# A change to a kernel

A Trainium2 kernel in Tile for eight cores. Each change is traced through the code before it is run; then its result is given, and at the end why.

## The inputs

From the reference program:

~~~python
kernel_name = 'mk_seq_postln_d1_jaxref_r8_5fa99a'
~~~

The reference program's inputs, by name, type and shape, before any split over the cores:

~~~text
L0_attn_x: bfloat16 [8, 512, 128]
L0_attn_W_in: bfloat16 [512, 128]
L0_attn_conv_w: bfloat16 [256, 1, 4]
L0_attn_conv_b: bfloat16 [256]
L0_attn_W_xproj: bfloat16 [33, 256]
L0_attn_W_dt: bfloat16 [256, 1]
L0_attn_b_dt: bfloat16 [256]
L0_attn_A_log: bfloat16 [256, 16]
L0_attn_D: bfloat16 [256]
L0_attn_W_out: bfloat16 [128, 256]
L0_ffn_Wr: bfloat16 [128, 8]
L0_ffn_W1: bfloat16 [8, 128, 512]
L0_ffn_W2: bfloat16 [8, 512, 128]
~~~

## The kernel

This version passes the check below. Lines that stand in the diff are not repeated here, as marked.

~~~python
import concourse.bass as bass
from concourse import mybir
BF = mybir.dt.bfloat16
F32 = mybir.dt.float32
U32 = mybir.dt.uint32
Op = mybir.AluOpType
AF = mybir.ActivationFunctionType
P = 128
T = 512
# ... lines 10 to 25 stand in the diff
    x_in = ins["L0_attn_x"]
    out = outs[0]
    with tc.sbuf_pool(name="const", bufs=1) as cp, tc.sbuf_pool(name="work", bufs=2) as wp, \
            tc.tile_pool(name="dram", bufs=1, space=bass.MemoryType.DRAM) as dp, \
            tc.psum_pool(name="psd", bufs=3) as psd, tc.psum_pool(name="psy", bufs=1) as psy, \
            tc.psum_pool(name="psg", bufs=3) as psg, tc.manual_schedule():
        def gps(name="g"):
            return psg.tile([P, 512], F32, name=name, tag="g")
        def dps(name="d"):
# ... lines 35 to 58 stand in the diff
        V.memset(ones[:], 1.0)
        ident = cp.tile([P, P], BF, name="ident")
        G.affine_select(out=ident[:], in_=ones[:], compare_op=Op.is_equal, fill=0.0, base=0,
                        pattern=[[-1, P]], channel_multiplier=1)
        avg = cp.tile([P, P], BF, name="avg")
        V.memset(avg[:], 1.0 / P)
        iota8 = cp.tile([P, 8], F32, name="iota8")
        G.iota(iota8[:], pattern=[[1, 8]], base=0, channel_multiplier=0, allow_small_or_imprecise_dtypes=True)
        mhalf = cp.tile([P, 1], F32, name="mhalf")
        V.memset(mhalf[:], -0.5)
        xT = cp.tile([P, 3 + T], BF, name="xT")
        V.memset(xT[:, 0:3], 0.0)
        at = {}
        for g in range(4):
# ... lines 73 to 78 stand in the diff
        ps_x = gps("ps_xT")
# ... lines 80 to 131 stand in the diff
        bt = cp.tile([P, NT, NS], BF, name="bt")
        ps_bt = dps("ps_bt")
        for n in range(NT):
            for h in range(2):
                PE.matmul(ps_bt[:, n * NS:(n + 1) * NS], xc[:, h, n * P:(n + 1) * P], wxT[:, h, 1:17],
                          start=(h == 0), stop=(h == 1))
        V.tensor_copy(bt[:], ps_bt[:, :64].rearrange("p (n s) -> p n s", n=NT))
        ct = cp.tile([NS, T], BF, name="ct")
        ps_ct = dps("ps_ct")
# ... lines 141 to 146 stand in the diff
        for n in range(NT):
            c = cp.tile([P, NS, P], BF, name=f"cb{n}")
            SP.dma_start(out=c[:], in_=c_d[n].unsqueeze(0).broadcast_to([P, NS, P]))
            cb.append(c)
        w1 = cp.tile([P, 8, 512], BF, name="w1")
        SP.dma_start(out=w1[:], in_=ins["L0_ffn_W1"].rearrange("e d h -> d e h"))
        w2 = cp.tile([P, 8, 4, P], BF, name="w2")
        SP.dma_start(out=w2[:], in_=ins["L0_ffn_W2"].rearrange("e (p c) d -> p e c d", c=4))
        delta = cp.tile([P, 2, T], F32, name="delta")
        dx = cp.tile([P, 2, T], BF, name="dx")
        dxT = cp.tile([P, NT, 2, P], BF, name="dxT")
        for h in range(2):
            S.activation(delta[:, h, :], ps_dt[:], AF.Softplus, bias=bdt[:, h:h + 1], scale=wdf[:, h:h + 1])
        diagB = cp.tile([P, NT, NS, P], BF, name="diagB")
        def diag_b(n, g):
            s0, s1 = 4 * g, 4 * g + 4
# ... lines 163 to 336 stand in the diff
                PE.matmul(ys[n][:, h, :], dD[:, h, :], xc[:, h, n * P:(n + 1) * P],
# ... lines 338 to 379 stand in the diff
~~~

## The check

Each version is built for the chip and then run in the instruction-level simulator with its race detector on. The run must end, and the outputs must be finite and agree with the reference within bounds. A version can fail by a data race, a semaphore race, a deadlock, NaN or inf, wrong values, a read of memory that it has not written, or a refusal by the build. The simulator fills memory that was never written with NaN and refuses most reads of bytes that still belong to an earlier tile. Tile gives a tile its slot at its first write; tiles of one tag take their slots in the order in which the code first writes them, while other ready work may be reordered; a deadlock over slots is found when the kernel is built. The race detector takes semaphore waits and drains, with what follows from them, as order. Queue order serves between TensorE's matmuls and transposes, except in the row-tile case below; on another engine it does not order a compute instruction's write after an earlier compute instruction's read, whatever the distance. It also counts as data races, when nothing orders them, two engines on one PSUM bank and 32-partition quadrant, reads included; two matmuls from different row tiles of one tiling mode into one bank and quadrant; and two Pool instructions in which different Q7 cores both read or both write the same 16 partitions, the cores being counted from each operand's start partition. A wait on an engine's compute instruction covers its earlier compute instructions. Most reads of SBUF or PSUM bytes last written under another tensor's name are refused, padding included.

## Change 1, to the kernel above

~~~diff
--- before.py
+++ after.py
@@ -10,16 +10,92 @@
 NS = 16
 NT = 4
 EPS = 1e-5
-LAG = 3
-WARM = 20
+LAT = 200.0
+LAT_SAME = 127.0
+WARM = 27
+FILL = (3, 20, 28, 31)
+HC_V = {2, 6, 10, 14, 22, 31}
+X1_S = (True, True, False, False)
+RES_S = (True, True, True, False)
+BPOW = 0.0
 def input_shard_spec():
     return {"L0_attn_x": (("core_a", "core_b", "hbm"), None, None)}
 def bank_order():
-    first = [(0, 0), (1, 0)]
-    for q in range(2, 8):
-        first += [(q - 2, 1), (q, 0)]
-    first += [(6, 1), (7, 1)]
+    first = [(0, 0), (0, 1), (1, 0)]
+    for q in range(2, 6):
+        first += [(q, 0), (q - 1, 1)]
+    first += [(6, 0), (7, 0), (5, 1), (6, 1), (7, 1)]
     return first + [(q, 2) for q in range(8)] + [(q, 3) for q in range(8)]
+class Graph:
+    def __init__(self, pools, free):
+        self.tasks, self.pools, self.free = [], pools, dict(free)
+    def add(self, eng, dur, emit, deps=(), after=(), alloc=None, frees=None, ready=0.0, bias=0.0):
+        self.tasks.append(dict(eng=eng, dur=dur, emit=emit, deps=[d for d in deps if d is not None],
+                               after=[d for d in after if d is not None], alloc=alloc,
+                               frees=list(frees or ()), ready=ready, bias=bias))
+        return len(self.tasks) - 1
+    def order(self):
+        ts = self.tasks
+        n = len(ts)
+        succ = [[] for _ in range(n)]
+        for i, t in enumerate(ts):
+            for d in t["deps"]:
+                succ[d].append((i, LAT_SAME if ts[d]["eng"] == t["eng"] else LAT))
+            for d in t["after"]:
+                succ[d].append((i, 0))
+        level = [0.0] * n
+        for i in reversed(range(n)):
+            level[i] = ts[i]["dur"] + max([lat + level[j] for j, lat in succ[i]], default=0)
+        prio = [level[i] + ts[i]["bias"] for i in range(n)]
+        left = [len(t["deps"]) + len(t["after"]) for t in ts]
+        rdy = [t["ready"] for t in ts]
+        avail = {i for i in range(n) if not left[i]}
+        slots = {p: [0.0] * k for p, k in self.pools.items()}
+        start = [None] * n
+        line = {"hc": [i for i in range(n) if ts[i]["alloc"] == "hc"]}
+        while avail:
+            best = None
+            for i in avail:
+                t = ts[i]
+                r = max(rdy[i], self.free[t["eng"]])
+                if t["alloc"]:
+                    if not slots[t["alloc"]] or (t["alloc"] in line and line[t["alloc"]][0] != i):
+                        continue
+                    r = max(r, min(slots[t["alloc"]]))
+                if best is None or r < best:
+                    best = r
+            pick = None
+            for i in avail:
+                t = ts[i]
+                r = max(rdy[i], self.free[t["eng"]])
+                if t["alloc"]:
+                    if not slots[t["alloc"]] or (t["alloc"] in line and line[t["alloc"]][0] != i):
+                        continue
+                    r = max(r, min(slots[t["alloc"]]))
+                if r <= best and (pick is None or (prio[i], -i) > (prio[pick], -pick)):
+                    pick = i
+            t = ts[pick]
+            avail.discard(pick)
+            if t["alloc"]:
+                slots[t["alloc"]].remove(min(slots[t["alloc"]]))
+            start[pick] = best
+            if t["alloc"] in line:
+                line[t["alloc"]].pop(0)
+            end = best + t["dur"]
+            self.free[t["eng"]] = end
+            for p in t["frees"]:
+                slots[p].append(end + LAT)
+            for j, lat in succ[pick]:
+                rdy[j] = max(rdy[j], end + lat)
+                left[j] -= 1
+                if not left[j]:
+                    avail.add(j)
+        assert all(x is not None for x in start)
+        self.start = start
+        return sorted(range(n), key=lambda i: (start[i], i))
+    def emit(self):
+        for i in self.order():
+            self.tasks[i]["emit"]()
 def kernel(tc, ins, outs):
     nc = tc.nc
     V, S, G, PE, SP = nc.vector, nc.scalar, nc.gpsimd, nc.tensor, nc.sync
@@ -35,24 +111,24 @@
             return psd.tile([P, 512], F32, name=name, tag="db")
         x_tok = cp.tile([P, NT, P], BF, name="x_tok")
         SP.dma_start(out=x_tok[:], in_=x_in[0].rearrange("(p n) m -> p n m", n=NT))
+        alog = cp.tile([P, 2, NS], BF, name="alog")
+        S.dma_start(out=alog[:], in_=ins["L0_attn_A_log"].rearrange("(p h) s -> p h s", h=2))
+        cw = cp.tile([P, 2, 4], BF, name="cw")
+        SP.dma_start(out=cw[:], in_=ins["L0_attn_conv_w"].rearrange("(p h) o k -> p h (o k)", h=2))
         w_in = cp.tile([P, 2, 2, P], BF, name="w_in")
         S.dma_start(out=w_in[:], in_=ins["L0_attn_W_in"].rearrange("(z p h) m -> p z h m", z=2, h=2))
-        cw = cp.tile([P, 2, 4], BF, name="cw")
-        SP.dma_start(out=cw[:], in_=ins["L0_attn_conv_w"].rearrange("(p h) o k -> p h (o k)", h=2))
         wx = cp.tile([33, 2 * P], BF, name="wx")
-        S.dma_start(out=wx[:], in_=ins["L0_attn_W_xproj"][:, :])
-        alog = cp.tile([P, 2, NS], BF, name="alog")
-        SP.dma_start(out=alog[:], in_=ins["L0_attn_A_log"].rearrange("(p h) s -> p h s", h=2))
+        SP.dma_start(out=wx[:], in_=ins["L0_attn_W_xproj"][:, :])
         cbias = cp.tile([P, 2], BF, name="cbias")
         SP.dma_start(out=cbias[:], in_=ins["L0_attn_conv_b"].rearrange("(p h) -> p h", h=2))
         wdp = cp.tile([P, 2], BF, name="wdp")
         SP.dma_start(out=wdp[:], in_=ins["L0_attn_W_dt"].rearrange("(p h) o -> p (h o)", h=2))
         bdt = cp.tile([P, 2], BF, name="bdt")
         SP.dma_start(out=bdt[:], in_=ins["L0_attn_b_dt"].rearrange("(p h) -> p h", h=2))
+        wo = cp.tile([P, 2 * P], BF, name="wo")
+        SP.dma_start(out=wo[:], in_=ins["L0_attn_W_out"][:, :])
         dpar = cp.tile([P, 2], BF, name="dpar")
         SP.dma_start(out=dpar[:], in_=ins["L0_attn_D"].rearrange("(p h) -> p h", h=2))
-        wo = cp.tile([P, 2 * P], BF, name="wo")
-        SP.dma_start(out=wo[:], in_=ins["L0_attn_W_out"][:, :])
         wr = cp.tile([P, 8], BF, name="wr")
         SP.dma_start(out=wr[:], in_=ins["L0_ffn_Wr"][:, :])
         ones = cp.tile([P, P], BF, name="ones")
@@ -73,6 +149,8 @@
             for h in range(2):
                 at[h, g] = cp.tile([P, NT, 4, P], F32, name=f"a{h}{g}")
                 V.memset(at[h, g][:].rearrange("p n s t -> p (n s) t")[:, :, 0:1], 0.0)
+        nA = cp.tile([P, 2, NS], F32, name="nA")
+        S.activation(nA[:], alog[:], AF.Exp)
         warm = dps("warm")
         for _ in range(WARM):
             PE.matmul(warm[:, :P], ones[:], ones[:], start=True, stop=True)
@@ -80,52 +158,55 @@
         for n in range(NT):
             PE.matmul(ps_x[:].rearrange("p (t n) -> p n t", n=NT)[:, n, :], x_tok[:, n, :], ident[:],
                       start=True, stop=True)
-        V.tensor_copy(xT[:, 3:259], ps_x[:, :256])
-        S.copy(xT[:, 259:], ps_x[:, 256:])
-        dk = cp.tile([P, 2, 4, P], BF, name="dk")
-        G.affine_select(out=dk[:, 1], in_=cw[:, 1, :].unsqueeze(2).broadcast_to([P, 4, P]),
-                        compare_op=Op.is_equal, fill=0.0, base=0, pattern=[[0, 4], [-1, P]], channel_multiplier=1)
-        V.tensor_tensor(dk[:, 0], ident[:].unsqueeze(1).broadcast_to([P, 4, P]),
-                        cw[:, 0, :].unsqueeze(2).broadcast_to([P, 4, P]), Op.mult)
+        V.tensor_copy(xT[:, 3:], ps_x[:])
         wz = cp.tile([P, 2, P], BF, name="wz")
         ps_w = gps("ps_wz")
         for h in range(2):
             PE.matmul(ps_w[:, h * P:(h + 1) * P], w_in[:, 1, h, :], ident[:], start=True, stop=True)
+        tiny = cp.tile([P, 1], F32, name="tiny")
+        S.activation(tiny[:], mhalf[:], AF.Silu)
         S.copy(wz[:], ps_w[:, :256].rearrange("p (h d) -> p h d", h=2))
+        dk = cp.tile([P, 2, 4, P], BF, name="dk")
         wc = cp.tile([P, 2, 4, P], BF, name="wc")
         pw = [gps("ps_wc0"), dps("ps_wc1")]
         for h in (1, 0):
+            G.affine_select(out=dk[:, h], in_=cw[:, h, :].unsqueeze(2).broadcast_to([P, 4, P]),
+                            compare_op=Op.is_equal, fill=0.0, base=0, pattern=[[0, 4], [-1, P]], channel_multiplier=1)
             for k in range(4):
                 PE.matmul(pw[h][:, k * P:(k + 1) * P], w_in[:, 0, h, :], dk[:, h, k, :], start=True, stop=True)
         S.copy(wc[:, 1], pw[1][:].rearrange("p (k d) -> p k d", k=4))
         V.tensor_copy(wc[:, 0], pw[0][:].rearrange("p (k d) -> p k d", k=4))
-        nA = cp.tile([P, 2, NS], F32, name="nA")
-        S.activation(nA[:], alog[:], AF.Exp)
         xc = cp.tile([P, 2, T], BF, name="xc")
         sz = cp.tile([P, 2, T], BF, name="sz")
-        pz = [dps("ps_z0"), dps("ps_z1")]
+        pz = [gps("ps_z0"), gps("ps_z1")]
         for h in range(2):
             PE.matmul(pz[h][:], wz[:, h, :], xT[:, 3:], start=True, stop=True)
-        pc = [gps("ps_cv0"), gps("ps_cv1")]
+        pc = [gps("ps_cv0"), dps("ps_cv1")]
         for h in (1, 0):
             for k in range(4):
                 PE.matmul(pc[h][:], wc[:, h, k, :], xT[:, k:k + T], start=(k == 0), stop=(k == 3))
+        S.activation(sz[:, 0, :], pz[0][:], AF.Silu)
+        S.activation(sz[:, 1, :], pz[1][:], AF.Silu)
+        for h in (1, 0):
+            S.activation(xc[:, h, :], pc[h][:], AF.Silu, bias=cbias[:, h:h + 1])
+        V.tensor_scalar(nA[:], nA[:], -1.0, None, Op.mult)
         wxT = cp.tile([P, 2, 33], BF, name="wxT")
         wdt = cp.tile([P, 2, P], BF, name="wdt")
-        ps_wx = gps("ps_wx")
+        ps_wx = dps("ps_wx")
         wxv = wx[:].rearrange("j (d h) -> j h d", h=2)
         for h in range(2):
             PE.matmul(ps_wx[:, h * 33:(h + 1) * 33], wxv[:, h, :], ident[:33, :33], start=True, stop=True)
             PE.matmul(ps_wx[:, 128 + h * P:128 + (h + 1) * P], wxv[0:1, h, :], ones[0:1, :], start=True, stop=True)
+        V.tensor_copy(wdt[:], ps_wx[:, 128:384].rearrange("p (h d) -> p h d", h=2))
         V.tensor_copy(wxT[:], ps_wx[:, :66].rearrange("p (h d) -> p h d", h=2))
-        V.tensor_copy(wdt[:], ps_wx[:, 128:384].rearrange("p (h d) -> p h d", h=2))
         wdf = cp.tile([P, 2], F32, name="wdf")
         V.tensor_copy(wdf[:], wdp[:])
-        V.tensor_scalar(nA[:], nA[:], -1.0, None, Op.mult)
-        for h in range(2):
-            S.activation(sz[:, h, :], pz[h][:], AF.Silu)
-        for h in (1, 0):
-            S.activation(xc[:, h, :], pc[h][:], AF.Silu, bias=cbias[:, h:h + 1])
+        dD = cp.tile([P, 2, P], BF, name="dD")
+        idr = cp.tile([P, P + 8], BF, name="idr")
+        woT = cp.tile([P, 2, P + 8], BF, name="woT")
+        V.tensor_copy(idr[:, :P], ident[:])
+        for h in range(2):
+            V.tensor_scalar(dD[:, h, :], ident[:], dpar[:, h:h + 1], None, Op.mult)
         ps_dt = gps("ps_dt")
         for h in (1, 0):
             PE.matmul(ps_dt[:], wdt[:, h, :], xc[:, h, :], start=(h == 1), stop=(h == 0))
@@ -141,6 +222,14 @@
         for h in range(2):
             PE.matmul(ps_ct[:NS, :], wxT[:, h, 17:33], xc[:, h, :], start=(h == 0), stop=(h == 1))
         V.tensor_copy(ct[:], ps_ct[:NS, :])
+        ps_wo = gps("ps_wo")
+        wov = wo[:].rearrange("m (d h) -> m h d", h=2)
+        PE.matmul(ps_wo[:, 272:280], avg[:], wr[:], start=True, stop=True)
+        V.tensor_tensor(idr[:, P:], wr[:], ps_wo[:, 272:280], Op.subtract)
+        for h in range(2):
+            PE.matmul(ps_wo[:, h * 136:h * 136 + P], wov[:, h, :], ident[:], start=True, stop=True)
+            PE.matmul(ps_wo[:, h * 136 + P:(h + 1) * 136], wov[:, h, :], idr[:, P:], start=True, stop=True)
+        V.tensor_copy(woT[:], ps_wo[:, :272].rearrange("p (h d) -> p h d", h=2))
         c_d = dp.tile([NT, NS, P], BF, name="c_d")
         SP.dma_start(out=c_d[:].rearrange("n s t -> s n t"), in_=ct[:].rearrange("s (n t) -> s n t", n=NT))
         cb = []
@@ -163,174 +252,68 @@
             G.affine_select(out=diagB[:, n, s0:s1], in_=bt[:, n, s0:s1].unsqueeze(2).broadcast_to([P, 4, P]),
                             compare_op=Op.is_equal, fill=0.0, base=0,
                             pattern=[[0, 4], [-1, P]], channel_multiplier=1)
-        for g in range(2):
-            diag_b(0, g)
-            diag_b(1, g)
-        for n in range(NT):
+        a0 = cp.tile([P, NT, 8, 4], F32, name="a0")
+        res = cp.tile([P, NT, P], BF, name="res")
+        every = [cp.tile([P, 8, P], BF, name=f"every{n}") for n in range(NT)]
+        chs = [None] + [cp.tile([P, 8, 4], BF, name=f"ch{n}") for n in range(1, NT)]
+        y02 = psy.tile([P, 2, 2, P], F32, name="y02", tag="y02")
+        y13 = psy.tile([P, 2, 2, P], F32, name="y13", tag="y13")
+        ys = [y02[:, 0], y13[:, 0], y02[:, 1], y02[:, 0]]
+        pys = [y13[:, 1, n % 2, :] for n in range(NT)]
+        hts, dbs, hcs, dxps = {}, {}, {}, {}
+        st8 = [dict() for _ in range(NT)]
+        order = bank_order()
+        pos = {b: i for i, b in enumerate(order)}
+        gr = Graph(dict(g=3, db=3, hc=6), dict(V=20200.0, S=21290.0, G=18250.0, PE=20200.0, SP=0.0))
+        DX = 20000.0
+        def small(d, key, cols=1, dt=F32):
+            t = d[key] = wp.tile([P, cols], dt, name=key, tag=key, bufs=2 if cols > 8 else 3)
+            return t
+        def f_dx(n):
             t0 = n * P
             V.tensor_tensor(dx[:, :, t0:t0 + P], delta[:, :, t0:t0 + P], xc[:, :, t0:t0 + P], Op.mult)
-            ps = (gps if n % 2 else dps)("ps_dxT")
+        def f_dxt(n):
+            t0 = n * P
+            ps = dxps[n] = gps("ps_dxT")
             for h in range(2):
                 PE.matmul(ps[:, h * P:(h + 1) * P], dx[:, h, t0:t0 + P], ident[:], start=True, stop=True)
-            V.tensor_copy(dxT[:, n], ps[:, :256].rearrange("p (h d) -> p h d", h=2))
-        a0 = cp.tile([P, NT, 8, 4], F32, name="a0")
-        def exps(q, lo, hi):
+        def f_dxc(n):
+            V.tensor_copy(dxT[:, n], dxps[n][:, :256].rearrange("p (h d) -> p h d", h=2))
+        def f_a0(h):
+            G.tensor_tensor(a0[:].rearrange("p n (g h) s -> p n h g s", h=2)[:, :, h],
+                            delta[:, h, :].rearrange("p (n t) -> p n t", n=NT)[:, :, 0:1].unsqueeze(3).broadcast_to([P, NT, 4, 4]),
+                            nA[:, h, :].rearrange("p (g s) -> p g s", g=4).unsqueeze(1).broadcast_to([P, NT, 4, 4]), Op.mult)
+        def f_exps(q, lo, hi):
             h, g = q % 2, q // 2
             dv = delta[:, h, :].rearrange("p (n t) -> p n t", n=NT)[:, lo:hi, 1:]
             for s in range(4):
                 S.activation(at[h, g][:, lo:hi, s, 1:], dv, AF.Exp, scale=nA[:, h, 4 * g + s:4 * g + s + 1])
-        res = cp.tile([P, NT, P], BF, name="res")
-        every = [cp.tile([P, 8, P], BF, name=f"every{n}") for n in range(NT)]
-        hts = {}
-        chs = [None] + [cp.tile([P, 8, 4], BF, name=f"ch{n}") for n in range(1, NT)]
-        y02 = psy.tile([P, 2, 2, P], F32, name="y02", tag="y02")
-        y13 = psy.tile([P, 2, 2, P], F32, name="y13", tag="y13")
-        ys = [y02[:, 0], y13[:, 0], y02[:, 1], y13[:, 1]]
-        dD = cp.tile([P, 2, P], BF, name="dD")
-        idr = cp.tile([P, P + 8], BF, name="idr")
-        woT = cp.tile([P, 2, P + 8], BF, name="woT")
-        order = bank_order()
-        last = {n: max(i for i, b in enumerate(order) if b[1] == n) for n in range(NT)}
-        bg = {}
-        def at_step(k, f, *a):
-            bg.setdefault(k, []).append((f, a))
-        def epi_weights():
-            V.tensor_copy(idr[:, :P], ident[:])
-            ps = gps("ps_wo")
-            wov = wo[:].rearrange("m (d h) -> m h d", h=2)
-            PE.matmul(ps[:, 272:280], avg[:], wr[:], start=True, stop=True)
-            V.tensor_tensor(idr[:, P:], wr[:], ps[:, 272:280], Op.subtract)
-            for h in range(2):
-                PE.matmul(ps[:, h * 136:h * 136 + P], wov[:, h, :], ident[:], start=True, stop=True)
-                PE.matmul(ps[:, h * 136 + P:(h + 1) * 136], wov[:, h, :], idr[:, P:], start=True, stop=True)
-            V.tensor_copy(woT[:], ps[:, :272].rearrange("p (h d) -> p h d", h=2))
-        def rstd(src):
-            st = wp.tile([P, 6], F32, name="st", tag="st")
-            V.bn_stats(st[:], src)
-            mv = wp.tile([P, 2], F32, name="mv", tag="mv", bufs=4)
-            V.bn_aggr(mv[:], st[:])
-            ve = wp.tile([P, 1], F32, name="ve", tag="ve")
-            V.tensor_scalar(ve[:], mv[:, 1:2], EPS, None, Op.add)
-            rs = wp.tile([P, 1], F32, name="rs", tag="rs", bufs=4)
-            G.tensor_tensor(rs[:], ve[:], mhalf[:], Op.pow)
-            return mv, rs
-        st8 = [dict() for _ in range(NT)]
-        def e_gate(n):
-            d = st8[n]
-            t0 = n * P
-            yg = wp.tile([P, 2, P], BF, name="yg", tag="yg")
-            V.tensor_tensor(yg[:], ys[n], sz[:, :, t0:t0 + P], Op.mult)
-            r1 = d["r1"] = gps("r1")
-            PE.matmul(r1[:, :136], xT[:, 3 + t0:3 + t0 + P], idr[:], start=True, stop=False)
-            for h in range(2):
-                PE.matmul(r1[:, :136], yg[:, h, :], woT[:, h, :], start=False, stop=(h == 1))
-        def e_stats(n):
-            d = st8[n]
-            r1 = d["r1"]
-            lg = wp.tile([P, 8], F32, name="lg", tag="lg")
-            V.tensor_copy(lg[:], r1[:, P:136])
-            d["ln"] = rstd(r1[:, :P])
-            m8 = d["m8"] = wp.tile([P, 8], F32, name="m8", tag="m8")
-            V.max(m8[:], lg[:])
-            i8 = wp.tile([P, 8], U32, name="i8", tag="i8")
-            V.max_index(i8[:], m8[:], lg[:])
-            i0 = wp.tile([P, 1], F32, name="i0", tag="i0")
-            V.tensor_copy(i0[:], i8[:, 0:1])
-            oh = wp.tile([P, 8], BF, name="oh", tag="oh")
-            V.tensor_scalar(oh[:], iota8[:], i0[:], None, Op.is_equal)
-            dm = d["dm"] = wp.tile([P, 8, P], BF, name="dm", tag="dm")
-            G.affine_select(out=dm[:], in_=oh[:].unsqueeze(2).broadcast_to([P, 8, P]),
-                            compare_op=Op.is_equal, fill=0.0, base=0,
-                            pattern=[[0, 8], [-1, P]], channel_multiplier=1)
-        def e_norm(n):
-            d = st8[n]
-            mv, rs = d["ln"]
-            x1 = d["x1"] = wp.tile([P, P], BF, name="x1", tag="x1", bufs=3)
-            V.tensor_scalar(x1[:], d["r1"][:, :P], mv[:, 0:1], rs[:], Op.subtract, Op.mult)
-            df = wp.tile([P, 1], F32, name="df", tag="df")
-            V.tensor_scalar(df[:], d["m8"][:, 0:1], d["m8"][:, 1:2], rs[:], Op.subtract, Op.mult)
-            th = d["th"] = wp.tile([P, 1], F32, name="th", tag="th", bufs=3)
-            S.activation(th[:], df[:], AF.Tanh, scale=0.5)
-        def e_disp(n):
-            d = st8[n]
-            xm = d["xm"] = wp.tile([P, 8, P], BF, name="xm", tag="xm")
-            for q in range(2):
-                px = gps("px")
-                PE.matmul(px[:], d["x1"][:], d["dm"][:, 4 * q:4 * q + 4, :], start=True, stop=True)
-                S.copy(xm[:, 4 * q:4 * q + 4, :], px[:].rearrange("p (e t) -> p e t", e=4))
-            d["ha"] = wp.tile([P, 32, P], BF, name="ha", tag="ha")
-        def e_up(n, e):
-            d = st8[n]
-            ph = gps("ph")
-            for c in range(4):
-                PE.matmul(ph[:, c * P:(c + 1) * P], w1[:, e].rearrange("p (j c) -> p c j", c=4)[:, c], d["xm"][:, e, :],
-                          start=True, stop=True)
-            S.activation(d["ha"][:, 4 * e:4 * e + 4, :], ph[:].rearrange("p (k t) -> p k t", k=4), AF.Gelu)
-        def e_down(n, e):
-            d = st8[n]
-            if e == 0:
-                d["py"] = gps("py")
-            for c in range(4):
-                PE.matmul(d["py"][:, :P], d["ha"][:, 4 * e + c, :], w2[:, e, c, :],
-                          start=(e == 0 and c == 0), stop=(e == 7 and c == 3))
-        def e_res(n):
-            d = st8[n]
-            wt = wp.tile([P, 1], F32, name="wt", tag="wt")
-            V.tensor_scalar(wt[:], d["th"][:], 0.5, 0.5, Op.mult, Op.add)
-            r2 = d["r2"] = wp.tile([P, P], F32, name="r2", tag="r2")
-            V.scalar_tensor_tensor(r2[:], d["py"][:, :P], wt[:], d["x1"][:], Op.mult, Op.add)
-            d["ln2"] = rstd(r2[:])
-        def e_out(n):
-            d = st8[n]
-            mv, rs = d["ln2"]
-            V.tensor_scalar(res[:, n, :], d["r2"][:], mv[:, 0:1], rs[:], Op.subtract, Op.mult)
-            cc.remote_dma_broadcast_einops(every[n][:], res[:, n], remote_sem=cc.sems[n], repeat="R p f -> S p R f")
-            cc.wait_inc(cc.sems[n], 16, acquire=[every[n][:]])
-            SP.dma_start(out=out[:, n * P:(n + 1) * P, :].rearrange("r p f -> p r f"), in_=every[n][:])
-        def a_firsts():
-            for h in range(2):
-                G.tensor_tensor(a0[:].rearrange("p n (g h) s -> p n h g s", h=2)[:, :, h],
-                                delta[:, h, :].rearrange("p (n t) -> p n t", n=NT)[:, :, 0:1].unsqueeze(3).broadcast_to([P, NT, 4, 4]),
-                                nA[:, h, :].rearrange("p (g s) -> p g s", g=4).unsqueeze(1).broadcast_to([P, NT, 4, 4]), Op.mult)
-            S.activation(a0[:], a0[:], AF.Exp)
-        def carry_batch(n, lo, hi):
-            G.tensor_tensor(chs[n][:, lo:hi].unsqueeze(3), hts[n - 1][:, lo:hi, :, P - 1:P],
-                            a0[:, n, lo:hi].unsqueeze(3), Op.mult)
-        exps(0, 0, 1)
-        at_step(0, exps, 0, 1, NT)
-        at_step(0, a_firsts)
-        for q in range(1, 8):
-            at_step(max(0, 2 * q - 3), exps, q, 0, NT)
-        for i, (n, g) in enumerate([(0, 2), (1, 2), (0, 3), (1, 3)]):
-            at_step(i, diag_b, n, g)
-        for g in range(4):
-            at_step(8 + 2 * g, diag_b, 2, g)
-            at_step(16 + 2 * g, diag_b, 3, g)
-        at_step(3, epi_weights)
-        epi = {n: last[n] + LAG + 1 for n in range(NT)}
-        mm0 = {0: 21, 1: 25, 2: 30, 3: 39}
-        for n in range(NT):
-            k = epi[n]
-            at_step(k, e_gate, n)
-            at_step(k + 1, e_stats, n)
-            at_step(k + 2, e_norm, n)
-            at_step(max(k + 3, mm0[n] - 1), e_disp, n)
-            for e in range(8):
-                at_step(mm0[n] + e // 2, e_up, n, e)
-                at_step(mm0[n] + e // 2 + 1, e_down, n, e)
-            at_step(mm0[n] + 6, e_res, n)
-            at_step(mm0[n] + 7, e_out, n)
-        for n in (2, 3):
-            at_step(last[n - 1] - 3, carry_batch, n, 0, 4)
-            at_step(last[n - 1] + 1, carry_batch, n, 4, 8)
-        dbs = {}
-        hcs = {}
-        def db_main(p):
+        def f_ch(n, lo, hi, eng):
+            eng.tensor_tensor(chs[n][:, lo:hi].unsqueeze(3), hts[n - 1][:, lo:hi, :, P - 1:P],
+                              a0[:, n, lo:hi].unsqueeze(3), Op.mult)
+        def f_db(p, fill):
             q, n = order[p]
             db = dbs[p] = psd.tile([P, 4, P], F32, name="db", tag="db")
+            if fill:
+                PE.matmul(db[:], ident[:], diagB[:, 0, 0:4, :], start=True, stop=True)
             PE.matmul(db[:], dxT[:, n, q % 2, :], diagB[:, n, 4 * (q // 2):4 * (q // 2) + 4, :],
                       start=True, stop=(n == 0))
-        def sigma(p):
+        def f_carry(p):
+            q, n = order[p]
+            PE.matmul(dbs[p][:, :, 0:1], ident[:], chs[n][:, q].unsqueeze(2), start=False, stop=True)
+        def f_scan(p):
+            q, n = order[p]
+            h, g = q % 2, q // 2
+            if n not in hts:
+                hts[n] = wp.tile([P, 8, 4, P], BF, name=f"ht{n}", tag="ht", bufs=3)
+            V.tensor_tensor_scan(hts[n][:, q].rearrange("p s t -> p (s t)"),
+                                 at[h, g][:, n].rearrange("p s t -> p (s t)"),
+                                 dbs[p][:].rearrange("p s t -> p (s t)"), 0.0, Op.mult, Op.add)
+        def f_hc(p, eng):
+            q, n = order[p]
+            hc = hcs[p] = wp.tile([P, 4, P], BF, name="hc", tag="hc", bufs=6)
+            eng.tensor_tensor(hc[:], hts[n][:, q], cb[n][:, 4 * (q // 2):4 * (q // 2) + 4, :], Op.mult)
+        def f_sigma(p):
             q, n = order[p]
             h, g = q % 2, q // 2
             if g == 0:
@@ -338,42 +321,227 @@
                           start=(h == 0), stop=False)
             for s in range(4):
                 PE.matmul(ys[n][:, h, :], ident[:], hcs[p][:, s, :], start=False, stop=(q == 7 and s == 3))
-        def hcmul(p, eng):
-            q, n = order[p]
-            hc = hcs[p] = wp.tile([P, 4, P], BF, name="hc", tag="hc", bufs=7)
-            eng.tensor_tensor(hc[:], hts[n][:, q], cb[n][:, 4 * (q // 2):4 * (q // 2) + 4, :], Op.mult)
-        on_v = {p for p in range(32) if p % 4 == 2} | {31}
+        def f_yg(n):
+            yg = st8[n]["yg"] = wp.tile([P, 2, P], BF, name="yg", tag="yg")
+            V.tensor_tensor(yg[:], ys[n], sz[:, :, n * P:(n + 1) * P], Op.mult)
+        def f_r1(n):
+            r1 = st8[n]["r1"] = gps("r1")
+            PE.matmul(r1[:, :136], xT[:, 3 + n * P:3 + (n + 1) * P], idr[:], start=True, stop=False)
+            for h in range(2):
+                PE.matmul(r1[:, :136], st8[n]["yg"][:, h, :], woT[:, h, :], start=False, stop=(h == 1))
+            st8[n]["rt"] = r1
+        def f_rt(n):
+            rt = small(st8[n], "rt", 136)
+            S.copy(rt[:], st8[n]["r1"][:, :136])
+        def f_bn(n, src, key):
+            V.bn_stats(small(st8[n], key, 6)[:], st8[n][src][:, :P])
+        def f_max(n):
+            V.max(small(st8[n], "m8", 8)[:], st8[n]["rt"][:, P:136])
+        def f_idx(n):
+            V.max_index(small(st8[n], "i8", 8, U32)[:], st8[n]["m8"][:], st8[n]["rt"][:, P:136])
+        def f_aggr(n, key, k):
+            V.bn_aggr(small(st8[n], "mv" + k, 2)[:], st8[n][key][:])
+        def f_ve(n, k):
+            V.tensor_scalar(small(st8[n], "ve" + k)[:], st8[n]["mv" + k][:, 1:2], EPS, None, Op.add)
+        def f_pow(n, k):
+            G.tensor_tensor(small(st8[n], "rs" + k)[:], st8[n]["ve" + k][:], mhalf[:], Op.pow)
+        def f_i0(n):
+            V.tensor_copy(small(st8[n], "i0")[:], st8[n]["i8"][:, 0:1])
+        def f_oh(n):
+            V.tensor_scalar(small(st8[n], "oh" if n < 3 else "ohf", 8, BF if n < 3 else F32)[:], iota8[:],
+                            st8[n]["i0"][:], None, Op.is_equal)
+            st8[n]["oh"] = st8[n]["oh" if n < 3 else "ohf"]
+        def f_dm(n):
+            dm = st8[n]["dm"] = wp.tile([P, 8, P], BF, name="dm", tag="dm")
+            G.affine_select(out=dm[:], in_=st8[n]["oh"][:].unsqueeze(2).broadcast_to([P, 8, P]),
+                            compare_op=Op.is_equal, fill=0.0, base=0,
+                            pattern=[[0, 8], [-1, P]], channel_multiplier=1)
+        def f_nb(n, k):
+            V.tensor_scalar(small(st8[n], "nb" + k)[:], st8[n]["mv" + k][:, 0:1], st8[n]["rs" + k][:], -1.0,
+                            Op.mult, Op.mult)
+        def f_norm(n, src, dst, k, eng):
+            d = st8[n]
+            if eng == "S":
+                S.activation(dst, d[src][:, :P], AF.Identity, bias=d["nb" + k][:], scale=d["rs" + k][:])
+            else:
+                V.tensor_scalar(dst, d[src][:, :P], d["mv" + k][:, 0:1], d["rs" + k][:], Op.subtract, Op.mult)
+        def f_x1(n, eng):
+            x1 = st8[n]["x1"] = wp.tile([P, P], BF, name="x1", tag="x1", bufs=3)
+            f_norm(n, "rt", x1[:], "a", eng)
+        def f_df(n):
+            d = st8[n]
+            V.tensor_scalar(small(d, "df")[:], d["m8"][:, 0:1], d["m8"][:, 1:2], d["rsa"][:], Op.subtract, Op.mult)
+        def f_th(n):
+            S.activation(small(st8[n], "th")[:], st8[n]["df"][:], AF.Tanh, scale=0.5)
+        def f_wt(n):
+            V.tensor_scalar(small(st8[n], "wt")[:], st8[n]["th"][:], 0.5, 0.5, Op.mult, Op.add)
+        def f_px(n, q):
+            px = st8[n][f"px{q}"] = gps("px")
+            PE.matmul(px[:], st8[n]["x1"][:], st8[n]["dm"][:, 4 * q:4 * q + 4, :], start=True, stop=True)
+        def f_xm(n, q):
+            d = st8[n]
+            if "xm" not in d:
+                d["xm"] = wp.tile([P, 8, P], BF, name="xm", tag="xm")
+            S.copy(d["xm"][:, 4 * q:4 * q + 4, :], d[f"px{q}"][:].rearrange("p (e t) -> p e t", e=4))
+        def f_up(n, e):
+            d = st8[n]
+            rhs = d["xm"][:, e, :] if n < 3 else d["x1T"][:]
+            ph = d[f"ph{e}"] = gps("ph") if n < 3 else dps("ph")
+            for c in range(4):
+                PE.matmul(ph[:, c * P:(c + 1) * P], w1[:, e].rearrange("p (j c) -> p c j", c=4)[:, c], rhs,
+                          start=True, stop=True)
+        def f_gelu(n, e):
+            d = st8[n]
+            if "ha" not in d:
+                d["ha"] = wp.tile([P, 32, P], BF, name="ha", tag="ha")
+            S.activation(d["ha"][:, 4 * e:4 * e + 4, :], d[f"ph{e}"][:].rearrange("p (k t) -> p k t", k=4), AF.Gelu)
+        def f_down(n, e):
+            d = st8[n]
+            if n == 3:
+                d[f"pe{e}"] = gps("pe")
+            dst = pys[n] if n < 3 else d[f"pe{e}"][:, :P]
+            for c in range(4):
+                PE.matmul(dst, d["ha"][:, 4 * e + c, :], w2[:, e, c, :],
+                          start=(c == 0 and (n == 3 or e == 0)), stop=(c == 3 and (n == 3 or e == 7)))
+        def f_r2(n):
+            d = st8[n]
+            d["r2"] = wp.tile([P, P], F32, name="r2", tag="r2")
+            V.scalar_tensor_tensor(d["r2"][:], pys[n], d["wt"][:], d["x1"][:], Op.mult, Op.add)
+        def f_ow():
+            d = st8[3]
+            V.tensor_scalar(small(d, "ow", 8)[:], d["oh"][:], d["wt"][:], None, Op.mult)
+        def f_acc(e):
+            d = st8[3]
+            nacc = wp.tile([P, P], F32, name="acc", tag="acc")
+            V.scalar_tensor_tensor(nacc[:], d[f"pe{e}"][:, :P], d["ow"][:, e:e + 1],
+                                   d["x1"][:] if e == 0 else d["r2"][:], Op.mult, Op.add)
+            d["r2"] = nacc
+        def f_keep():
+            keep = dps("keep")
+            for _ in range(12):
+                PE.matmul(keep[:, :P], ones[:], ones[:], start=True, stop=True)
+        def f_pt():
+            pt = st8[3]["pt"] = dps("pt")
+            PE.matmul(pt[:, :P], st8[3]["x1"][:], ident[:], start=True, stop=True)
+        def f_x1T():
+            t = st8[3]["x1T"] = wp.tile([P, P], BF, name="x1T", tag="x1T", bufs=1)
+            V.tensor_copy(t[:], st8[3]["pt"][:, :P])
+        def f_send(n):
+            cc.remote_dma_broadcast_einops(every[n][:], res[:, n], remote_sem=cc.sems[n], repeat="R p f -> S p R f")
+        def f_store(n):
+            cc.wait_inc(cc.sems[n], 16, acquire=[every[n][:]])
+            SP.dma_start(out=out[:, n * P:(n + 1) * P, :].rearrange("r p f -> p r f"), in_=every[n][:])
+        A = gr.add
+        def B(f, *a):
+            return lambda: f(*a)
+        dxc, diag = [], {}
+        for n in range(NT):
+            i = A("V", 335, B(f_dx, n), ready=DX)
+            i = A("PE", 140, B(f_dxt, n), [i], alloc="g")
+            dxc.append(A("V", 331, B(f_dxc, n), [i], frees=["g"]))
+        for n in range(NT):
+            for g in range(4):
+                diag[n, g] = A("G", 579, B(diag_b, n, g))
+        az = [A("G", 249, B(f_a0, h), ready=DX) for h in range(2)]
+        ex = {}
+        prev = None
+        def exps(q, lo, hi, dur):
+            nonlocal prev
+            prev = A("S", dur, B(f_exps, q, lo, hi), after=[prev])
+            for n in range(lo, hi):
+                ex[q, n] = prev
+        exps(0, 0, 1, 1172)
+        a0x = prev = A("S", 200, lambda: S.activation(a0[:], a0[:], AF.Exp), az, after=[prev])
+        exps(0, 1, 2, 1172)
+        for q in (1, 2):
+            exps(q, 0, 2, 1592)
+        for q in range(3, 8):
+            exps(q, 0, NT, 2440)
+        for q in range(3):
+            exps(q, 2, NT, 1592)
+        gl = A("S", 1377, lambda: S.activation(tiny[:], mhalf[:], AF.Gelu), after=[prev])
+        scan, hc, sg, chb = {}, {}, {}, {}
+        last = {n: max(i for i, b in enumerate(order) if b[1] == n) for n in range(NT)}
+        tile_end = {}
+        prev_sg = {}
+        ps_ = prev_db = None
+        for p, (q, n) in enumerate(order):
+            fill = FILL[0] <= p < FILL[1] or FILL[2] <= p < FILL[3]
+            need = prev_db = A("PE", 266 * (1 + fill), B(f_db, p, fill), [dxc[n], diag[n, q // 2]], after=[prev_db],
+                               alloc="db")
+            if n:
+                if n == 1:
+                    c = A("V", 73, B(f_ch, n, q, q + 1, V), [scan[pos[q, 0]], a0x])
+                else:
+                    if q % 4 == 0:
+                        chb[n, q // 4] = A("G", 183, B(f_ch, n, q, q + 4, G),
+                                           [scan[pos[k, n - 1]] for k in range(q, q + 4)] + [a0x])
+                    c = chb[n, q // 4]
+                need = A("PE", 10, B(f_carry, p), [c], after=[need])
+            scan[p] = ps_ = A("V", 1116, B(f_scan, p), [need, ex[q, n]], after=[ps_], frees=["db"])
+            on_v = p in HC_V
+            hc[p] = A("V" if on_v else "G", 335 if on_v else 1107, B(f_hc, p, V if on_v else G), [scan[p]],
+                      alloc="hc", ready=25000.0, bias=1e5 * on_v)
+            aft = [prev_sg.get(n)]
+            if q == 0 and n >= 2:
+                aft += [sg[last[0]], sg[last[2]] if n == 3 else None]
+            sg[p] = prev_sg[n] = A("PE", 264 + (66 if q < 2 else 0), B(f_sigma, p), [hc[p]], after=aft, frees=["hc"])
+        prev_dn = sg[last[1]]
+        for n in range(NT):
+            i = A("V", 335, B(f_yg, n), [sg[last[n]]])
+            r1 = A("PE", 210, B(f_r1, n), [i], alloc="g" )
+            rt = A("S", 164, B(f_rt, n), [r1], frees=["g"]) if n < 3 else r1
+            bn = A("V", 202, B(f_bn, n, "rt", "st"), [rt])
+            mx = A("V", 77, B(f_max, n), [rt])
+            ix = A("V", 77, B(f_idx, n), [mx])
+            ag = A("V", 75, B(f_aggr, n, "st", "a"), [bn])
+            ve = A("V", 69, B(f_ve, n, "a"), [ag])
+            pw_ = A("G", 505, B(f_pow, n, "a"), [ve], bias=BPOW)
+            i0 = A("V", 69, B(f_i0, n), [ix])
+            oh = A("V", 133, B(f_oh, n), [i0])
+            if n < 3:
+                dm = A("G", 1033, B(f_dm, n), [oh])
+                if X1_S[n]:
+                    nb = A("V", 130, B(f_nb, n, "a"), [pw_])
+                    x1 = A("S", 387, B(f_x1, n, "S"), [nb], after=[gl])
+                else:
+                    x1 = A("V", 256, B(f_x1, n, "V"), [pw_])
+            else:
+                x1 = A("V", 319, B(f_x1, n, "V"), [pw_], frees=["g"])
+                kp = A("PE", 800, f_keep, after=[r1, prev_db], alloc="db")
+                pt = A("PE", 66, f_pt, [x1], after=[kp], alloc="db", frees=["db"])
+                xt = A("V", 198, f_x1T, [pt], frees=["db"])
+            df = A("V", 190, B(f_df, n), [pw_, mx])
+            th = A("S", 94, B(f_th, n), [df], after=[gl])
+            wt = A("V", 69, B(f_wt, n), [th])
+            if n < 3:
+                xm = []
+                for k in range(2):
+                    i = A("PE", 266, B(f_px, n, k), [x1, dm], alloc="g")
+                    xm.append(A("S", 478, B(f_xm, n, k), [i], frees=["g"], after=[gl]))
+            else:
+                ow = A("V", 133, f_ow, [wt, oh])
+            acc = None
+            for e in range(8):
+                up = A("PE", 270, B(f_up, n, e), [xm[e // 4] if n < 3 else xt], alloc="g" if n < 3 else "db")
+                ge = A("S", 478, B(f_gelu, n, e), [up], frees=["g" if n < 3 else "db"], after=[gl])
+                if n < 3:
+                    prev_dn = A("PE", 270, B(f_down, n, e), [ge], after=[prev_dn])
+                else:
+                    dn = A("PE", 270, B(f_down, n, e), [ge], alloc="g")
+                    acc = A("V", 263, B(f_acc, e), [dn, ow, acc], frees=["g"])
+            if n < 3:
+                acc = A("V", 263, B(f_r2, n), [prev_dn, wt, x1])
+            i = A("V", 202, B(f_bn, n, "r2", "sr"), [acc])
+            i = A("V", 75, B(f_aggr, n, "sr", "b"), [i])
+            i = A("V", 69, B(f_ve, n, "b"), [i])
+            i = A("G", 505, B(f_pow, n, "b"), [i], bias=BPOW)
+            if RES_S[n]:
+                i = A("V", 130, B(f_nb, n, "b"), [i])
+                i = A("S", 387, lambda n=n: f_norm(n, "r2", res[:, n, :], "b", "S"), [i])
+            else:
+                i = A("V", 256, lambda n=n: f_norm(n, "r2", res[:, n, :], "b", "V"), [i])
+            i = A("G", 130, B(f_send, n), [i])
+            A("SP", 400 if n < 3 else 4600, B(f_store, n), [i])
         with tc.collective(replica_groups=[list(range(8))], shared_outs=[e[:] for e in every], sems=NT) as cc:
-            for h in range(2):
-                V.tensor_scalar(dD[:, h, :], ident[:], dpar[:, h:h + 1], None, Op.mult)
-            for p in range(3):
-                db_main(p)
-            n_steps = 32 + LAG + 30
-            for p in range(n_steps):
-                if 0 <= p - LAG < 32:
-                    sigma(p - LAG)
-                for f, a in bg.get(p, ()):
-                    f(*a)
-                if p + 1 < 32:
-                    q1, n1 = order[p + 1]
-                    if n1:
-                        if n1 == 1:
-                            V.tensor_tensor(chs[1][:, q1].unsqueeze(2), hts[0][:, q1, :, P - 1:P],
-                                            a0[:, 1, q1].unsqueeze(2), Op.mult)
-                        PE.matmul(dbs[p + 1][:, :, 0:1], ident[:], chs[n1][:, q1].unsqueeze(2), start=False, stop=True)
-                if p < 32:
-                    q, n = order[p]
-                    h, g = q % 2, q // 2
-                    if n not in hts:
-                        hts[n] = wp.tile([P, 8, 4, P], BF, name=f"ht{n}", tag="ht", bufs=3)
-                    V.tensor_tensor_scan(hts[n][:, q].rearrange("p s t -> p (s t)"),
-                                         at[h, g][:, n].rearrange("p s t -> p (s t)"),
-                                         dbs[p][:].rearrange("p s t -> p (s t)"), 0.0, Op.mult, Op.add)
-                    if p not in on_v:
-                        hcmul(p, G)
-                if p - 1 in on_v and p < 32:
-                    hcmul(p - 1, V)
-                if p == 31:
-                    hcmul(31, V)
-                if p + 3 < 32:
-                    db_main(p + 3)
+            gr.emit()
~~~

### Trace

1. Hunks in order.
 - Constants, `bank_order` and `class Graph`: a list scheduler that fixes emission order. Its pools model only `g`, `db` and `hc`.
 - Input DMAs: reordered, with some moved between SP and S.
 - Setup: `nA`, `dk`, `dD`, `idr`, `woT` are moved and `tiny` is new; gps/dps tags change.
 - Main part: `ys`, `pys` are laid out in the banks `y02`, `y13`. Work becomes `f_*` tasks, with small tiles from `small` (bufs 2 or 3).
 - Tail: `gr.emit()` replaces the step loop inside `tc.collective`.

2. Setup. Is any moved read ahead of its writer? `idr[:, :P]` and `dD` read `ident` and `dpar`, both written earlier. `idr[:, P:]` is written by the subtract of `ps_wo[:, 272:280]` before the matmuls read it. `ps_wo` holds 2*136+8 = 280 columns, inside 512. `tiny` is written from `mhalf`, already set. `V.tensor_scalar(nA...)` follows the Exp. Every read has a writer under the same name.

3. PSUM banks. Tags g 3 + db 3 + y02 + y13 = 8 banks. `y02` is 2*2*128*4 = 2048 bytes, one bank. Tile 0 starts only at q=0 (`start=(h == 0)`), which clears the bank's bits; q=1 then overwrites. Tile 2's start waits through `aft` for `sg[last[0]]`, and tile 3's for `sg[last[2]]`. `pys` shares `y13` with `ys[1]`, and `prev_dn = sg[last[1]]` puts its first start after tile 1's sums. No open group loses its bits.

4. Tile 3 reuses `y02[:, 0]`. Is `f_yg(0)` emitted before sigma of (0,3), p=24? No edge says so, hence the schedule must be run. `bank_order` gives p=0..15: (0,0),(0,1),(1,0),(2,0),(1,1),(3,0),(2,1),(4,0),(3,1),(5,0),(4,1),(6,0),(7,0),(5,1),(6,1),(7,1); `last[0]` = 12.
 S begins at 21290: 1172, 200, 1172, 2*1592, then 5*2440, so q=7 exps end at 39218. Scan 12 starts at 39418 and ends at 40534; scan 13 ends at 41650. The carry multiply for (7,1) has a shorter path than scan 14, so scan 14 goes first, ending at 42766, then `f_ch` ends at 42839. Scan 15 must wait 200+10+200, until 43249. hc(12) ends at 41841, and sigma 12 at about 42646 behind a filled db matmul. `f_yg(0)` is ready near 42846 and falls in that V gap, long before p=24. That question closes by the schedule.

5. What does V do next? Scan 15 starts near 43500. The exps for q=0..2 of tiles 2 and 3 end at 40810, 42402, 43994, before scans 16, 17, 18 need them. The carries of tiles 2 and 3 come from G, at least four scans ahead. A db slot returns 200 after its scan, and db plus carry needs under 900 of the two scans left. Scan-to-scan is an `after` edge with latency 0. So scans 15 to 31 are ready back to back, and priority decides everything else on V.

6. Priorities (`level`). From scan 31: 1116, hc, sigma, tile 3's norm, one up/gelu/down, eight accumulates (8*263+7*127), final norm, and a 4600 store: about 17500. Earlier scans are higher by 1116 each. From `f_bn(0)`: norm, px, xm, up, gelu, 24 chained downs (6480) and the final norm of tile 2: about 14700. `pick` takes the larger at equal time. Hence `f_bn(0)`, `f_max(0)`, `f_yg(1)` and `f_yg(2)` lose to every scan and wait until scan 31 ends. Call that time 0, about 62800.

7. The tail on this schedule. bn(0) 0 to 202, hc31 to 537, then max, aggr, yg(1) to 1024, idx, ve(0) to 1170, yg(2) to 1505. pow(0) ends about 1875, and x1(0) goes on S about 2405. xm(0) starts after 3400. Tile 0's eight gelus at 478 each begin near 4800, so down(0,7) and `f_r2(0)` come no earlier than about 8600.
 Tile 3: sigma 31 ends near 1000, yg(3) near 1840, r1 2250, bn, aggr, ve to 3050, pow to 3755, `f_x1(3)` near 3955. Contention of a few hundred does not close a gap of more than 4000.

8. Slots not modelled by Graph. `wp.tile([P, P], BF, name="x1", tag="x1", bufs=3)` gives three slots for four tiles. x1(0) is last read by `V.scalar_tensor_tensor(d["r2"][:], pys[n], d["wt"][:], d["x1"][:], ...)`, a V instruction. Whichever of x1(2) and x1(3) is written fourth is a V write, and both come before `f_r2(0)` in V's emission order. That write needs x1(0)'s slot, and x1(0) is released only by `f_r2(0)`, behind it on V. The Trainium skill's PSUM page says VectorE's queue is strict FIFO, so nothing later passes it. The order is fixed under `tc.manual_schedule()`, whose exact freedom is not printed.

9. Others of the kind. `small(..., "wt")` has bufs 3: wt(3) comes after th(3), near 5000, also before `f_r2(0)`, which reads wt(0). `rt` has 136 columns, hence bufs=2: rt(2) reaches S near 2115, while x1(0), which reads rt(0) on S, is near 2405. That is a narrower margin with the same cycle. `ht` has bufs 3 for four tiles, but ht0's readers (hc up to p=12, carries of tile 1) are emitted before scan 24, so that one is harmless.

10. Remaining places. `f_keep` takes a db tile that is only written; the extra `frees` of pt and xt balance the count. `V.max_index` writes U32. pow on G has SBUF operands only. `hc` bufs 6 matches the modelled pool, and its first writes follow `line`. Each `cc.wait_inc(cc.sems[n], 16, ...)` uses its own semaphore, after its send.

11. Weighing. The banks, start flags and writers hold. The riskiest PSUM reuse, `ys[3]` over `ys[0]`, is saved by the gap before scan 15. What does not hold is slot reuse: the graph pushes the epilogues of tiles 0 to 2 behind the last scan, while x1 and wt have three slots for four tiles and their release lies later on the same V queue. The forecast is a slot cycle found at the build. The main doubt is the hand-run schedule and how much `manual_schedule` may still reorder.

Verdict before the run: it deadlocks (chance of passing: 32 in 100).

### Result

The version deadlocked.

~~~text
concourse.bass_interp.DeadlockException: Deadlock detected!
Tile rt_797 (needed by I-798, InstTensorCopy from kernel.py::335) is waiting for a slot of tag 'rt' (without tag= or offset=, a tile's tag is its name) of pool 'work' (bufs=2); all of that tag's slots are held by rt_775, rt_787.
If the tiles on a line above must be live at the same time, raise bufs= for their tag or give some of them another tag.
Core 0, ins I-849, InstMax from kernel.py::339 deadlocked waiting for instruction I-798, InstTensorCopy from kernel.py::335 to complete in instruction I-849
Core 0, ins I-851, InstTensorScalarPtr from kernel.py::360 deadlocked waiting for instruction I-849, InstMax from kernel.py::339 to start in instruction I-851
Core 0, ins I-853, InstTensorScalarPtr from kernel.py::351 deadlocked waiting for instruction I-851, InstTensorScalarPtr from kernel.py::360 to start in instruction I-853
Core 0, ins I-855, InstTensorCopy from kernel.py::349 deadlocked waiting for instruction I-853, InstTensorScalarPtr from kernel.py::351 to start in instruction I-855
Core 0, ins I-857, InstActivation from kernel.py::365 deadlocked waiting for instruction I-851, InstTensorScalarPtr from kernel.py::360 to complete in instruction I-857
Core 0, ins I-857, InstActivation from kernel.py::365 deadlocked waiting for instruction I-798, InstTensorCopy from kernel.py::335 to start in instruction I-857
Core 0, ins I-859, InstMaxIndex from kernel.py::341 deadlocked waiting for instruction I-849, InstMax from kernel.py::339 to complete in instruction I-859
Core 0, ins I-859, InstMaxIndex from kernel.py::341 deadlocked waiting for instruction I-798, InstTensorCopy from kernel.py::335 to complete in instruction I-859
Core 0, ins I-859, InstMaxIndex from kernel.py::341 deadlocked waiting for instruction I-855, InstTensorCopy from kernel.py::349 to start in instruction I-859
Core 0, ins I-861, InstBNStats from kernel.py::337 deadlocked waiting for instruction I-798
~~~

## Trying a fix

Step 9 found it: rt_797 is tile 2's copy, I-798, while rt_775 and rt_787 hold both slots. Activation I-857, reading tile 0's rt, waits for I-798 to start. Three tiles need three slots. Step 8's `x1` and four-tile `small` tags need four.

~~~diff
--- before.py
+++ after.py
@@ -243,5 +243,5 @@
         SP.dma_start(out=w2[:], in_=ins["L0_ffn_W2"].rearrange("e (p c) d -> p e c d", c=4))
         delta = cp.tile([P, 2, T], F32, name="delta")
-        dx = cp.tile([P, 2, T], BF, name="dx")
+        dx = cp.tile([P, 2, T], BF, name="dx", tag="dk")
         dxT = cp.tile([P, NT, 2, P], BF, name="dxT")
         for h in range(2):
@@ -268,5 +268,5 @@
         DX = 20000.0
         def small(d, key, cols=1, dt=F32):
-            t = d[key] = wp.tile([P, cols], dt, name=key, tag=key, bufs=2 if cols > 8 else 3)
+            t = d[key] = wp.tile([P, cols], dt, name=key, tag=key, bufs=3 if cols > 8 else 4)
             return t
         def f_dx(n):
@@ -367,5 +367,5 @@
                 V.tensor_scalar(dst, d[src][:, :P], d["mv" + k][:, 0:1], d["rs" + k][:], Op.subtract, Op.mult)
         def f_x1(n, eng):
-            x1 = st8[n]["x1"] = wp.tile([P, P], BF, name="x1", tag="x1", bufs=3)
+            x1 = st8[n]["x1"] = wp.tile([P, P], BF, name="x1", tag="x1", bufs=4)
             f_norm(n, "rt", x1[:], "a", eng)
         def f_df(n):
~~~

With one slot per tile, `rt`, `x1` and the small tags never wait for a release. That adds about 1408 bytes per partition to roughly 212,400, near the 208 KiB limit. `dx` therefore takes the 2048-byte slot of `dk`, whose last matmuls come before `f_dx`. The remaining risk is a hidden cycle over `ha`, `xm` or `dm`, which have two slots, though tile 0 is emitted well ahead there. Chance of passing: 68 in 100.

The patched version stopped with an error in the simulator.

~~~text
concourse.bass_interp.WorkerFailure: Worker process crashed during simulation: 1 (exit code 1), 2 (exit code 1), 3 (exit code 1), 4 (exit code 1), 5 (exit code 1), 6 (exit code 1), 7 (exit code 1), 8 (exit code 1)
Worker 1 raised RuntimeError: Attempt to read from psum tensor y02_316 but that data is in the middle of an accumulation group.
(The other workers' errors are in this exception's `raised`, and on stderr.)
~~~

### A second try, on top of the first

The slot deadlock is gone; a fault it hid shows. A VectorE read met `y02` in an open accumulation group. Only `f_yg` reads `y02`. `ys[0]`, `ys[2]` and `ys[3]` share its bank, and `f_sigma` sets `stop` only at q=7, s=3. The `aft` edges order a later tile's start after the earlier sums, not after `f_yg`. Which read failed is not printed. The change set this off by putting `ys[3]` into `y02` and by ranking `f_yg` on V. A repair can order each start after the earlier read. `y13` has no such edge either: `f_down` can start before `f_yg(1)` or the previous tile's `f_r2` has read.

~~~diff
--- before.py
+++ after.py
@@ -464,5 +464,5 @@
         last = {n: max(i for i, b in enumerate(order) if b[1] == n) for n in range(NT)}
         tile_end = {}
-        prev_sg = {}
+        prev_sg, ygt = {}, {}
         ps_ = prev_db = None
         for p, (q, n) in enumerate(order):
@@ -485,9 +485,11 @@
             aft = [prev_sg.get(n)]
             if q == 0 and n >= 2:
-                aft += [sg[last[0]], sg[last[2]] if n == 3 else None]
+                aft += [ygt[0], ygt[2] if n == 3 else None]
             sg[p] = prev_sg[n] = A("PE", 264 + (66 if q < 2 else 0), B(f_sigma, p), [hc[p]], after=aft, frees=["hc"])
-        prev_dn = sg[last[1]]
+            if p == last[n]:
+                ygt[n] = A("V", 335, B(f_yg, n), [sg[p]], bias=1e5)
+        prev_dn = ygt[1]
         for n in range(NT):
-            i = A("V", 335, B(f_yg, n), [sg[last[n]]])
+            i = ygt[n]
             r1 = A("PE", 210, B(f_r1, n), [i], alloc="g" )
             rt = A("S", 164, B(f_rt, n), [r1], frees=["g"]) if n < 3 else r1
@@ -532,5 +534,5 @@
                     acc = A("V", 263, B(f_acc, e), [dn, ow, acc], frees=["g"])
             if n < 3:
-                acc = A("V", 263, B(f_r2, n), [prev_dn, wt, x1])
+                acc = prev_dn = A("V", 263, B(f_r2, n), [prev_dn, wt, x1])
             i = A("V", 202, B(f_bn, n, "r2", "sr"), [acc])
             i = A("V", 75, B(f_aggr, n, "sr", "b"), [i])
~~~

Each start in `y02` or `y13` is now emitted after the read of the group before it, and Tile turns that order into waits. The bias lets `f_yg` pass the queued scans, so the sigmas behind it are not held to the end. The new edges alter the schedule: `yg` and `ha` have two slots that Graph does not model, and downs held for `f_r2` could close a cycle there. Tile 0's chain gains priority, which makes that less likely. Chance of passing: 69 in 100.

The patched version passed the check.

The run confirms that both faults are gone in the simulator; the patched version was not run on a chip. The patch cures them. Its `y13` edges give up overlap: the next tile's downs wait for `f_r2`. They, the bias and `dx` in `dk`'s slot were not tested alone. `Graph` still leaves the slots of `ha`, `xm` and `dm` unmodelled.

## Why change 1 failed

Two rules decide. The first, that a tile waits for a free slot of its tag, is in the message. `Graph` counts slots only for `g`, `db` and `hc`, so its order could put a third `rt` copy ahead of the last read of the first. The kernel before the change has no `rt` tag in its printed lines.

The second is a rule of the simulator: it refuses a read of PSUM data that it holds to be in an open accumulation group. The message gives that for `y02`, but not the columns. That a `stop` counts for the whole bank is inferred: `f_sigma` sets `stop` only on a matmul into the h=1 columns, and the patched version reads both halves without an error. The Trainium skill's PSUM page says that hardware allows a synchronised read in the middle of a group, so a late read of other, finished columns would be right on a chip. A read of `ys[0]` after tile 3's first sum would not be, since `ys[3]` takes the same columns. Before the change the step order kept it: `e_gate(n)` ran at `last[n] + LAG + 1`, one step after the tile's last sum, and for tile 0 that was before tile 2's first sum. `Graph` had no edge from `f_yg` to the next tile's first sum. Tile orders accesses as the code emits them, so it could not restore the missing order.

On a chip. The build stops while the instructions are being ordered, so no program exists and nothing reaches a chip.

The trace in hindsight. The outcome was right, but ranked on the wrong tag. Step 9 holds the cause of the deadlock, with "a narrower margin with the same cycle"; step 11 instead blames "x1 and wt have three slots for four tiles". Step 8's `x1` cycle was not run; the patched version gives `x1` and `wt` four slots, so it does not have it.

The second fault lies in steps 3, 4 and 11. Step 3 checks each start against the earlier sums and not against the read by `f_yg`. Step 4 sees that no edge exists, yet says "That question closes by the schedule". The numbers in the message speak against that: the first and the last of the three `rt` tiles are numbered only 22 apart, too few for the sigmas of p=16 to 23 to come between the first and the last. So `f_rt(0)`, and with it probably `f_yg(0)`, was emitted late, and step 11's "saved by the gap before scan 15" does not hold. Nor does its "The banks, start flags and writers hold", as far as the banks go. The first try left `Graph` as it was, and its run then stopped on a read of `y02` in an open group.

The doubt over reordering under `manual_schedule` is settled for this case: the `rt` cycle stood.

To carry over. When a list scheduler replaces a hand-written order, compare every pool tag's tile count with its `bufs`. For a tag the scheduler does not model, check that the last reader of the oldest tile is emitted before the write that reuses its slot. For tiles placed by hand in one PSUM bank, look for an edge from the read of each finished group to the start of the next; a gap in a hand-run schedule is no substitute.
